# A change to a kernel

A Trainium2 kernel in Tile. Each change is traced through the code before it is run; then its result is given, and at the end why.

## The reference

~~~python
import numpy as np
import jax
import jax.numpy as jnp
def _softmax(x, axis=-1):
    return jax.nn.softmax(x, axis=axis)
def _gelu(x):
    return jax.nn.gelu(x, approximate=True)
def _silu(x):
    return jax.nn.silu(x)
def _sigmoid(x):
    return jax.nn.sigmoid(x)
def _layernorm(x, axis=-1, eps=1e-5):
    m = jnp.mean(x, axis=axis, keepdims=True)
    v = jnp.var(x, axis=axis, keepdims=True)
    return (x - m) / jnp.sqrt(v + eps)
def _scatter_add(tgt, idx, src, axis=0):
    return tgt.at[idx].add(src)
def _segment_sum(src, seg, n):
    return jax.ops.segment_sum(src, seg, n)
kernel_name = 'mk_adj_preln_d1_adj_1024_03d2e8'
def setup_inputs(seed: int = 0):
    np.random.seed(seed)
    _w = jnp.asarray
    def _rec_inputs():
        import jax
        import jax.numpy as jnp
        _gk = jax.random.key(seed)
        x = 7.22e-05 + 1 * jax.random.normal(jax.random.fold_in(_gk, 1), (3327, 1024), jnp.float32)
        _a = jax.random.bernoulli(jax.random.fold_in(_gk, 2), 0.00240457, (3327, 3327))
        _a = jnp.logical_or(_a, jnp.swapaxes(_a, -1, -2))
        _a = jnp.logical_or(_a, jnp.eye(3327, dtype=bool))
        adj = _a.astype(jnp.int32)
        return x, adj
    x, adj = _rec_inputs()
    def _L0_gnn_setup():
        import jax, jax.numpy as jnp
        import numpy as np
        N, D, O = (8192, 1024, 1024)
        key = jax.random.key(seed)
        ks = jax.random.split(key, 6)
        s = 1.0 / np.sqrt(D)
        x = jax.random.normal(ks[0], (N, D), dtype=jnp.float32)
        adj = jax.random.randint(ks[1], (N, N), 0, 2, dtype=jnp.int32)
        Wf = jax.random.normal(ks[2], (D, D), dtype=jnp.float32) * s
        Wg = jax.random.normal(ks[3], (D, D), dtype=jnp.float32) * s
        W = jax.random.normal(ks[4], (D, O), dtype=jnp.float32) * s
        bf = jnp.zeros((D,), dtype=jnp.float32)
        bg = jnp.zeros((D,), dtype=jnp.float32)
        bW = jnp.zeros((O,), dtype=jnp.float32)
        return {'x': x, 'adj': adj, 'Wf': Wf, 'bf': bf, 'Wg': Wg, 'bg': bg, 'W': W, 'bW': bW}
    _L0_gnn_all = _L0_gnn_setup()
    _L0_gnn_in = {k: v for k, v in _L0_gnn_all.items() if k in ('Wf', 'bf', 'Wg', 'bg', 'W', 'bW', )}
    del _L0_gnn_all
    return {
        "x": x,
        "adj": adj,
        "L0_gnn_Wf": _L0_gnn_in["Wf"],
        "L0_gnn_bf": _L0_gnn_in["bf"],
        "L0_gnn_Wg": _L0_gnn_in["Wg"],
        "L0_gnn_bg": _L0_gnn_in["bg"],
        "L0_gnn_W": _L0_gnn_in["W"],
        "L0_gnn_bW": _L0_gnn_in["bW"],
    }
def reference(x, adj, L0_gnn_Wf, L0_gnn_bf, L0_gnn_Wg, L0_gnn_bg, L0_gnn_W, L0_gnn_bW):
    import jax
    import jax.numpy as jnp
    def _L0_gnn_ref(x, adj, Wf, bf, Wg, bg, W, bW):
        import jax, jax.numpy as jnp
        import numpy as np
        N, D, O = (8192, 1024, 1024)
        NEG = jnp.float32(-9000000000000000.0)
        f = x @ Wf + bf
        g = x @ Wg + bg
        e = jax.nn.relu(f @ g.T)
        scores = jnp.where(adj > 0, e, NEG)
        attention = jax.nn.softmax(scores, axis=1)
        x_W = x @ W + bW
        return attention @ x_W
    h = jnp.maximum(_layernorm(x, axis=-1), 0.0)
    x = x + _L0_gnn_ref(h, adj, L0_gnn_Wf, L0_gnn_bf, L0_gnn_Wg, L0_gnn_bg, L0_gnn_W, L0_gnn_bW)
    return x
~~~

## The kernel

This version passes the check below.

~~~python
from contextlib import ExitStack
import concourse.bass as bass
import concourse.tile as tile
from concourse import mybir
from concourse.masks import make_identity
from concourse._compat import with_exitstack
FP = mybir.dt.float32
I32 = mybir.dt.int32
AF = mybir.ActivationFunctionType
ALU = mybir.AluOpType
AX = mybir.AxisListType
PSUM = bass.MemoryType.PSUM
DRAM = bass.MemoryType.DRAM
NEG = -9000000000000000.0
BIG = 3.0e38
EPS = 1e-5
@with_exitstack
def kernel_body(
    ctx: ExitStack,
    tc: tile.TileContext,
    x: bass.AP,
    adj: bass.AP,
    Wf: bass.AP,
    bf: bass.AP,
    Wg: bass.AP,
    bg: bass.AP,
    W: bass.AP,
    bW: bass.AP,
    out: bass.AP,
):
    nc = tc.nc
    N, D = x.shape
    O = W.shape[1]
    P = 128
    CB = 512
    KD = D // P
    NT = (N + P - 1) // P
    NB = (N + CB - 1) // CB
    TPB = CB // P
    OH = O // CB
    R = 2
    def rows(t):
        return min(P, N - t * P)
    def cols(b):
        return min(CB, N - b * CB)
    const = ctx.enter_context(tc.tile_pool(name="const", bufs=1))
    big = ctx.enter_context(tc.tile_pool(name="big", bufs=1))
    dram = ctx.enter_context(tc.tile_pool(name="dram", bufs=1, space=DRAM))
    ident = const.tile([P, P], FP, name="ident")
    make_identity(nc, ident)
    eps = const.tile([P, 1], FP, name="eps")
    nc.gpsimd.memset(eps, EPS)
    bf_sb = const.tile([P, KD], FP, name="bf_sb")
    bg_sb = const.tile([P, KD], FP, name="bg_sb")
    T = [big.tile([P, KD, cols(b)], FP, name=f"T{b}") for b in range(NB)]
    xw_d = [dram.tile([rows(t), O], FP, name=f"xw_d{t}") for t in range(NT)]
    fT_d = [dram.tile([P, KD, rows(t)], FP, name=f"fT_d{t}") for t in range(NT)]
    with tc.tile_pool(name="weights", bufs=2) as wpool:
        def load_weight(w, name):
            w_sb = wpool.tile([P, KD, w.shape[1]], FP, tag="w", name=name)
            for k in range(KD):
                nc.gpsimd.dma_start(w_sb[:, k, :], w[k * P : (k + 1) * P, :])
            return w_sb
        with tc.tile_pool(name="ln", bufs=3) as ln, tc.tile_pool(name="lnc", bufs=1) as lnc, tc.tile_pool(
            name="p_tr", bufs=3, space=PSUM
        ) as p_tr, tc.tile_pool(name="p_xw", bufs=4, space=PSUM) as p_xw:
            bW_sb = lnc.tile([P, O], FP, name="bW_sb")
            def normed_T(t):
                n = rows(t)
                xt = ln.tile([P, D], FP, name="xt")
                nc.sync.dma_start(xt[:n], x[t * P : t * P + n, :])
                st = ln.tile([P, D // CB, 6], FP, name="st")
                for c in range(D // CB):
                    nc.vector.bn_stats(st[:n, c, :], xt[:n, c * CB : (c + 1) * CB])
                mv = ln.tile([P, 2], FP, name="mv")
                nc.vector.bn_aggr(mv[:n], st[:n])
                rstd = ln.tile([P, 1], FP, name="rstd")
                nc.scalar.activation(rstd[:n], mv[:n, 1:2], AF.Sqrt, bias=eps[:n])
                nc.vector.reciprocal(rstd[:n], rstd[:n])
                nc.vector.tensor_scalar(
                    xt[:n], xt[:n], mv[:n, 0:1], rstd[:n], op0=ALU.subtract, op1=ALU.mult
                )
                b, c0 = t // TPB, (t % TPB) * P
                for k0 in range(0, KD, 4):
                    ps = p_tr.tile([P, 4, P], FP, name="ps_tr")
                    for k in range(4):
                        nc.tensor.transpose(
                            ps[:, k, :n], xt[:n, (k0 + k) * P : (k0 + k + 1) * P], ident[:n, :n]
                        )
                    nc.scalar.activation(T[b][:, k0 : k0 + 4, c0 : c0 + n], ps[:, :, :n], AF.Relu)
            def xw_rows(t):
                n = rows(t)
                b, c0 = t // TPB, (t % TPB) * P
                xw = ln.tile([P, O], FP, name="xw")
                for o in range(OH):
                    ps = p_xw.tile([P, CB], FP, name="ps_xw")
                    for k in range(KD):
                        nc.tensor.matmul(
                            ps[:n],
                            T[b][:, k, c0 : c0 + n],
                            W_sb[:, k, o * CB : (o + 1) * CB],
                            start=(k == 0),
                            stop=(k == KD - 1),
                        )
                    nc.vector.tensor_add(
                        xw[:n, o * CB : (o + 1) * CB], ps[:n], bW_sb[:n, o * CB : (o + 1) * CB]
                    )
                nc.sync.dma_start(xw_d[t], xw[:n])
            W_sb = load_weight(W, "W_sb")
            nc.gpsimd.dma_start(bW_sb, bass.AP(tensor=bW.tensor, offset=bW.offset, ap=[[0, P], [1, O]]))
            nc.gpsimd.dma_start(bf_sb, bf.rearrange("(k p) -> p k", p=P))
            nc.gpsimd.dma_start(bg_sb, bg.rearrange("(k p) -> p k", p=P))
            Wf_sb = load_weight(Wf, "Wf_sb")
            normed_T(0)
            for t in range(NT):
                if t + 1 < NT:
                    normed_T(t + 1)
                xw_rows(t)
        with tc.tile_pool(name="stage", bufs=2) as stage, tc.tile_pool(
            name="p_fg", bufs=8, space=PSUM
        ) as p_fg:
            def project_T(b, w_sb, bias):
                n = cols(b)
                s = stage.tile([P, KD, CB], FP, name="s")
                for d in range(KD):
                    ps = p_fg.tile([P, CB], FP, name="ps_fg")
                    for k in range(KD):
                        nc.tensor.matmul(
                            ps[:, :n],
                            w_sb[:, k, d * P : (d + 1) * P],
                            T[b][:, k, :],
                            start=(k == 0),
                            stop=(k == KD - 1),
                        )
                    nc.scalar.activation(s[:, d, :n], ps[:, :n], AF.Identity, bias=bias[:, d : d + 1])
                return s
            for b in range(NB):
                s = project_T(b, Wf_sb, bf_sb)
                for t in range(b * TPB, min(NT, (b + 1) * TPB)):
                    c0 = (t % TPB) * P
                    nc.sync.dma_start(fT_d[t], s[:, :, c0 : c0 + rows(t)])
            Wg_sb = load_weight(Wg, "Wg_sb")
            for b in range(NB):
                s = project_T(b, Wg_sb, bg_sb)
                nc.vector.tensor_copy(T[b], s[:, :, : cols(b)])
    fpool = ctx.enter_context(tc.tile_pool(name="fT", bufs=2))
    spool = ctx.enter_context(tc.tile_pool(name="scores", bufs=2))
    ptpool = ctx.enter_context(tc.tile_pool(name="PT", bufs=1))
    apool = ctx.enter_context(tc.tile_pool(name="adj", bufs=3))
    mpool = ctx.enter_context(tc.tile_pool(name="limit", bufs=2))
    xwpool = ctx.enter_context(tc.tile_pool(name="xw", bufs=4))
    opool = ctx.enter_context(tc.tile_pool(name="res", bufs=2))
    small = ctx.enter_context(tc.tile_pool(name="small", bufs=4))
    p_s = ctx.enter_context(tc.tile_pool(name="p_s", bufs=2, space=PSUM))
    p_t = ctx.enter_context(tc.tile_pool(name="p_t", bufs=2, space=PSUM))
    p_o = ctx.enter_context(tc.tile_pool(name="p_o", bufs=1, space=PSUM))
    def attention(t):
        n = rows(t)
        fT = fpool.tile([P, KD, P], FP, name="fT")
        nc.sync.dma_start(fT[:, :, :n], fT_d[t])
        S = spool.tile([P, N], FP, name="S")
        mx = small.tile([P, NB], FP, name="mx")
        for b in range(NB):
            w = cols(b)
            a = apool.tile([P, CB], I32, name="a")
            nc.gpsimd.dma_start(a[:n, :w], adj[t * P : t * P + n, b * CB : b * CB + w])
            lim = mpool.tile([P, CB], FP, name="lim")
            nc.vector.tensor_scalar(lim[:n, :w], a[:n, :w], 0.0, BIG, op0=ALU.is_gt, op1=ALU.mult)
            nc.vector.tensor_scalar(lim[:n, :w], lim[:n, :w], NEG, None, op0=ALU.add)
            ps = p_s.tile([P, CB], FP, name="ps_s")
            for k in range(KD):
                nc.tensor.matmul(
                    ps[:n, :w], fT[:, k, :n], T[b][:, k, :], start=(k == 0), stop=(k == KD - 1)
                )
            sb = S[:n, b * CB : b * CB + w]
            nc.vector.scalar_tensor_tensor(sb, ps[:n, :w], 0.0, lim[:n, :w], op0=ALU.max, op1=ALU.min)
            nc.vector.tensor_reduce(mx[:n, b : b + 1], sb, AX.X, ALU.max)
        nmx = small.tile([P, 1], FP, name="nmx")
        nc.vector.tensor_reduce(nmx[:n], mx[:n], AX.X, ALU.max, negate=True)
        rs = small.tile([P, 1], FP, name="rs")
        nc.scalar.activation(S[:n], S[:n], AF.Exp, bias=nmx[:n], accum_out=rs[:n])
        nc.vector.reciprocal(rs[:n], rs[:n])
        return S, rs
    def transpose(t, S, PT):
        n = rows(t)
        c0 = (t % R) * P
        for g, j0 in enumerate(range(0, NT, 4)):
            js = range(j0, min(NT, j0 + 4))
            ps = p_t.tile([P, 4, P], FP, name="ps_t")
            for j in js:
                nc.tensor.transpose(
                    ps[: rows(j), j - j0, :n], S[:n, j * P : j * P + rows(j)], ident[:n, :n]
                )
            full = sum(rows(j) == P for j in js)
            for m, i0, i1 in ((P, 0, full), (rows(js[-1]), full, len(js))):
                if i1 > i0:
                    to, of = PT[:m, j0 + i0 : j0 + i1, c0 : c0 + n], ps[:m, i0:i1, :n]
                    if g % 2:
                        nc.scalar.copy(to, of)
                    else:
                        nc.vector.tensor_copy(to, of)
    def output(ts, PT, rss):
        acc = {
            (t, o): p_o.tile([P, CB], FP, name=f"acc{t % R}_{o}") for t in ts for o in range(OH)
        }
        for j in range(NT):
            m = rows(j)
            xw = xwpool.tile([P, O], FP, name="xw2")
            nc.sync.dma_start(xw[:m], xw_d[j])
            for t in ts:
                n = rows(t)
                c0 = (t % R) * P
                for o in range(OH):
                    nc.tensor.matmul(
                        acc[t, o][:n],
                        PT[:m, j, c0 : c0 + n],
                        xw[:m, o * CB : (o + 1) * CB],
                        start=(j == 0),
                        stop=(j == NT - 1),
                    )
        for t in ts:
            n = rows(t)
            r = opool.tile([P, O], FP, name="r")
            nc.gpsimd.dma_start(r[:n], x[t * P : t * P + n, :])
            for o in range(OH):
                ro = r[:n, o * CB : (o + 1) * CB]
                nc.vector.scalar_tensor_tensor(
                    ro, acc[t, o][:n], rss[t][:n], ro, op0=ALU.mult, op1=ALU.add
                )
            nc.gpsimd.dma_start(out[t * P : t * P + n, :], r[:n])
    S, rss = {}, {}
    PT = None
    for t in range(NT + 1):
        if t < NT:
            S[t], rss[t] = attention(t)
        if t:
            u = t - 1
            if u % R == 0:
                PT = ptpool.tile([P, NT, R * P], FP, name="PT")
            transpose(u, S[u], PT)
            if u % R == R - 1 or u == NT - 1:
                output(range(u - u % R, u + 1), PT, rss)
_INS = [
    "x", "adj", "L0_gnn_Wf", "L0_gnn_bf", "L0_gnn_Wg", "L0_gnn_bg", "L0_gnn_W", "L0_gnn_bW",
]
def kernel(**inputs):
    import numpy as _np
    import concourse.bacc as _bacc
    import concourse.tile as _tile
    from concourse import mybir as _mybir
    from concourse.bass_utils import run_bass_kernel_spmd as _run
    nc = _bacc.Bacc("TRN2", target_bir_lowering=False, num_devices=1)
    arrays, args = {}, []
    for name in _INS:
        a = _np.ascontiguousarray(inputs[name])
        arrays[f"in_{name}_dram"] = a
        args.append(nc.dram_tensor(f"in_{name}_dram", a.shape, _mybir.dt.from_np(a.dtype), kind="ExternalInput").ap())
    x = arrays["in_x_dram"]
    args.append(nc.dram_tensor("out_0_dram", x.shape, _mybir.dt.from_np(x.dtype), kind="ExternalOutput").ap())
    with _tile.TileContext(nc) as tc:
        kernel_body(tc, *args)
    r = _run(nc, [arrays], core_ids=[0])
    return r.results[0]["out_0_dram"]
~~~

## The check

Each version is built for the chip and then run in the instruction-level simulator with its race detector on. The run must end, and the outputs must be finite and agree with the reference within bounds. A version can fail by a data race, a semaphore race, a deadlock, NaN or inf, wrong values, a read of memory that it has not written, or a refusal by the build. The simulator fills memory that was never written with NaN and refuses most reads of bytes that still belong to an earlier tile. Tile gives a tile its slot at its first write; tiles of one tag take their slots in the order in which the code first writes them, while other ready work may be reordered; a deadlock over slots is found when the kernel is built.

## Change 1, to the kernel above

~~~diff
--- before.py
+++ after.py
@@ -2,7 +2,7 @@
 import concourse.bass as bass
 import concourse.tile as tile
 from concourse import mybir
-from concourse.masks import make_identity
+from concourse.masks import make_identity, make_upper_triangular
 from concourse._compat import with_exitstack
 FP = mybir.dt.float32
 I32 = mybir.dt.int32
@@ -14,8 +14,15 @@
 NEG = -9000000000000000.0
 BIG = 3.0e38
 EPS = 1e-5
+BF = mybir.dt.bfloat16
+SEG = 16
+KM = 40
+NBIN = 64
+CAPS = [37, 25, 23, 22, 21, 21, 20, 20, 19, 19, 18, 18, 17, 17, 17, 16, 16, 15, 15, 15, 14, 14, 13, 13, 12, 11]
+ONE_CHUNK = 20
+AHEAD = 3
 @with_exitstack
-def kernel_body(
+def dense_path(
     ctx: ExitStack,
     tc: tile.TileContext,
     x: bass.AP,
@@ -240,6 +247,409 @@
             transpose(u, S[u], PT)
             if u % R == R - 1 or u == NT - 1:
                 output(range(u - u % R, u + 1), PT, rss)
+@with_exitstack
+def edge_path(ctx: ExitStack, tc: tile.TileContext, x, adj, Wf, bf, Wg, bg, W, bW, out, flag):
+    nc = tc.nc
+    N, D = x.shape
+    O = W.shape[1]
+    P = 128
+    CB = 512
+    KD = D // P
+    NT = (N + P - 1) // P
+    OH = O // CB
+    SW = -(-N // SEG)
+    PW = KM + 2
+    def rows(t):
+        return min(P, N - t * P)
+    const = ctx.enter_context(tc.tile_pool(name="const", bufs=1))
+    wts = ctx.enter_context(tc.tile_pool(name="wts", bufs=1))
+    dram = ctx.enter_context(tc.tile_pool(name="dram", bufs=1, space=DRAM))
+    hd = dram.tile([N, D], FP, name="hd")
+    pd = dram.tile([N, PW], I32, name="pd")
+    ident = const.tile([P, P], FP, name="ident")
+    make_identity(nc, ident)
+    eps = const.tile([P, 1], FP, name="eps")
+    nc.gpsimd.memset(eps, EPS)
+    iotak = const.tile([P, KM], FP, name="iotak")
+    nc.gpsimd.iota(iotak, pattern=[[1, KM]], base=0, channel_multiplier=0, allow_small_or_imprecise_dtypes=True)
+    ones3 = const.tile([3, P], BF, name="ones3")
+    nc.gpsimd.memset(ones3, 1.0)
+    sel3 = const.tile([3, 3], FP, name="sel3")
+    make_identity(nc, sel3)
+    bads = const.tile([P, NT + 2], FP, name="bads")
+    nc.gpsimd.memset(bads, 0.0)
+    A_sb = wts.tile([P, KD, D], FP, name="A_sb")
+    u_sb = wts.tile([P, D], FP, name="u_sb")
+    c_sb = wts.tile([P, 1], FP, name="c_sb")
+    v3 = wts.tile([3, D], BF, name="v3")
+    bW3 = wts.tile([3, O], BF, name="bW3")
+    def split3(pool, to, of):
+        n = of.shape[1]
+        rest = pool.tile([3, n], FP, name="rest")
+        nc.vector.tensor_copy(rest, of)
+        part = pool.tile([3, n], BF, name="part")
+        acc = pool.tile([3, n], FP, name="part_acc")
+        for i in range(3):
+            nc.vector.tensor_copy(part, rest)
+            if i == 0:
+                nc.vector.tensor_scalar(acc, part, sel3[:, 0:1], None, op0=ALU.mult)
+            else:
+                nc.vector.scalar_tensor_tensor(acc, part, sel3[:, i : i + 1], acc, op0=ALU.mult, op1=ALU.add)
+            if i < 2:
+                nc.vector.tensor_sub(rest, rest, part)
+        nc.vector.tensor_copy(to, acc)
+    with ExitStack() as part1:
+        pool1 = lambda name, bufs, **kw: part1.enter_context(tc.tile_pool(name=name, bufs=bufs, **kw))
+        c1 = pool1("c1", 1)
+        wrow = pool1("wrow", 2)
+        wT = pool1("wT", 2)
+        ln = pool1("ln", 3)
+        apool = pool1("adj", 2)
+        kpool = pool1("key", 2)
+        cpool = pool1("cand", 2)
+        p_tr = pool1("p_tr", 2, space=PSUM)
+        p_mm = pool1("p_mm", 2, space=PSUM)
+        p_small = pool1("p_small", 2, space=PSUM)
+        iotaj = c1.tile([P, N], FP, name="iotaj")
+        nc.gpsimd.iota(iotaj, pattern=[[1, N]], base=1, channel_multiplier=0, allow_small_or_imprecise_dtypes=True)
+        iotad = c1.tile([P, NBIN], FP, name="iotad")
+        nc.gpsimd.iota(iotad, pattern=[[1, NBIN]], base=0, channel_multiplier=0, allow_small_or_imprecise_dtypes=True)
+        tri = c1.tile([P, P], BF, name="tri")
+        make_upper_triangular(nc, tri, val=1.0, diag=False)
+        onesb = c1.tile([P, P], BF, name="onesb")
+        nc.gpsimd.memset(onesb, 1.0)
+        onesd = c1.tile([P, NBIN], FP, name="onesd")
+        nc.gpsimd.memset(onesd, 1.0)
+        pay = c1.tile([P, NT, PW], I32, name="pay")
+        nc.gpsimd.iota(pay[:, :, KM : KM + 1], pattern=[[P, NT], [0, 1]], base=0, channel_multiplier=1)
+        deg = c1.tile([P, NT], FP, name="deg")
+        cnt = c1.tile([P, NT], FP, name="cnt")
+        rp = c1.tile([P, NT], FP, name="rp")
+        oh = c1.tile([P, NT, NBIN], BF, name="oh")
+        nc.gpsimd.memset(deg, 1.0)
+        nc.gpsimd.memset(cnt, 1.0)
+        nc.gpsimd.memset(rp, 0.0)
+        nc.gpsimd.memset(oh[:, NT - 1, :], 0.0)
+        def normed(t):
+            n = rows(t)
+            xt = ln.tile([P, D], FP, name="xt")
+            nc.sync.dma_start(xt[:n], x[t * P : t * P + n, :])
+            st = ln.tile([P, D // CB, 6], FP, name="st")
+            for c in range(D // CB):
+                nc.vector.bn_stats(st[:n, c, :], xt[:n, c * CB : (c + 1) * CB])
+            mv = ln.tile([P, 2], FP, name="mv")
+            nc.vector.bn_aggr(mv[:n], st[:n])
+            rstd = ln.tile([P, 1], FP, name="rstd")
+            nc.scalar.activation(rstd[:n], mv[:n, 1:2], AF.Sqrt, bias=eps[:n])
+            nc.vector.reciprocal(rstd[:n], rstd[:n])
+            nmr = ln.tile([P, 1], FP, name="nmr")
+            nc.vector.scalar_tensor_tensor(nmr[:n], mv[:n, 0:1], -1.0, rstd[:n], op0=ALU.mult, op1=ALU.mult)
+            nc.scalar.activation(xt[:n], xt[:n], AF.Relu, bias=nmr[:n], scale=rstd[:n])
+            nc.sync.dma_start(hd[t * P : t * P + n, :], xt[:n])
+        cum = {}
+        def edges(t):
+            n = rows(t)
+            a = apool.tile([P, N], I32, name="a")
+            nc.sync.dma_start(a[:n], adj[t * P : t * P + n, :])
+            r = kpool.tile([P, N], FP, name="r")
+            nc.scalar.activation(r[:n], a[:n], AF.Relu, accum_out=deg[:n, t : t + 1])
+            nc.gpsimd.tensor_mul(r[:n], r[:n], iotaj[:n])
+            cand = cpool.tile([P, SEG * 8], FP, name="cand")
+            for s in range(SEG):
+                nc.vector.max(cand[:n, s * 8 : s * 8 + 8], r[:n, s * SW : min(N, (s + 1) * SW)])
+            pos = cpool.tile([P, SEG * 8], BF, name="pos")
+            nc.vector.tensor_scalar(
+                pos[:n], cand[:n], 0.0, None, op0=ALU.is_gt, op1=ALU.add, accum_out=cnt[:n, t : t + 1]
+            )
+            lst = cpool.tile([P, KM], FP, name="lst")
+            for i in range(0, KM, 8):
+                nc.vector.max(lst[:n, i : i + 8], cand[:n])
+                if i + 8 < KM:
+                    nc.vector.match_replace(cand[:n], lst[:n, i : i + 8], cand[:n], 0.0)
+            nc.vector.tensor_scalar(lst[:n], lst[:n], float(N), 1.0, op0=ALU.min, op1=ALU.max)
+            nc.vector.tensor_scalar(pay[:n, t, :KM], lst[:n], -1.0, None, op0=ALU.add)
+            dg = cpool.tile([P, 1], FP, name="dg")
+            nc.vector.tensor_scalar(dg[:n], deg[:n, t : t + 1], float(NBIN - 1), None, op0=ALU.min)
+            nc.vector.tensor_copy(pay[:n, t, KM + 1 : KM + 2], dg[:n])
+            nc.vector.tensor_scalar(oh[:n, t, :], iotad[:n], dg[:n], None, op0=ALU.is_equal)
+            ps = p_small.tile([P, NBIN], FP, name="ps_pre")
+            nc.tensor.matmul(ps, tri, oh[:, t, :], start=True, stop=(t == 0))
+            new = cpool.tile([P, NBIN], BF, name="cum")
+            if t:
+                nc.tensor.matmul(ps, onesb, cum[t - 1], start=False, stop=True)
+                nc.vector.tensor_add(new, cum[t - 1], oh[:, t, :])
+            else:
+                nc.vector.tensor_copy(new, oh[:, t, :])
+            cum[t] = new
+            hit = cpool.tile([P, NBIN], FP, name="hit")
+            nc.vector.scalar_tensor_tensor(
+                hit[:n], ps[:n], 1.0, oh[:n, t, :], op0=ALU.mult, op1=ALU.mult, accum_out=rp[:n, t : t + 1]
+            )
+        def transposed(to, of):
+            for g in range(0, KD, 4):
+                ps = p_tr.tile([P, 4, P], FP, name="ps_tr")
+                for k in range(4):
+                    nc.tensor.transpose(ps[:, k, :], of[:, (g + k) * P : (g + k + 1) * P], ident)
+                nc.scalar.copy(to[:, g : g + 4, :], ps)
+        WgT = c1.tile([P, KD, D], FP, name="WgT")
+        bfT = c1.tile([P, KD], FP, name="bfT")
+        bgT = c1.tile([P, KD], FP, name="bgT")
+        bgr = c1.tile([P, KD, P], FP, name="bgr")
+        nc.gpsimd.dma_start(bfT, bf.rearrange("(k p) -> p k", p=P))
+        nc.gpsimd.dma_start(bgT, bg.rearrange("(k p) -> p k", p=P))
+        nc.vector.tensor_copy(bgr, bgT[:, :, None].to_broadcast([P, KD, P]))
+        def load_Wg(c):
+            wr = wrow.tile([P, D], FP, name="wr")
+            nc.sync.dma_start(wr, Wg[c * P : (c + 1) * P, :])
+            transposed(WgT[:, :, c * P : (c + 1) * P], wr)
+        def make_A(c):
+            wr = wrow.tile([P, D], FP, name="wr")
+            nc.sync.dma_start(wr, Wf[c * P : (c + 1) * P, :])
+            WfT = wT.tile([P, KD, P], FP, name="WfT")
+            transposed(WfT, wr)
+            for o in range(OH):
+                ps = p_mm.tile([P, CB], FP, name="ps_A")
+                for k in range(KD):
+                    nc.tensor.matmul(
+                        ps, WfT[:, k, :], WgT[:, k, o * CB : (o + 1) * CB], start=(k == 0), stop=(k == KD - 1)
+                    )
+                nc.scalar.copy(A_sb[:, c, o * CB : (o + 1) * CB], ps)
+            ps = p_small.tile([P, P], FP, name="ps_u")
+            for k in range(KD):
+                nc.tensor.matmul(ps, bgr[:, k, :], WfT[:, k, :], start=(k == 0), stop=(k == KD - 1))
+            nc.scalar.copy(u_sb[:, c * P : (c + 1) * P], ps)
+        def make_rows():
+            bf3 = c1.tile([P, KD, 3], FP, name="bf3")
+            nc.vector.tensor_copy(bf3, bfT[:, :, None].to_broadcast([P, KD, 3]))
+            bWf = c1.tile([3, O], FP, name="bWf")
+            nc.gpsimd.dma_start(bWf, bass.AP(tensor=bW.tensor, offset=bW.offset, ap=[[0, 3], [1, O]]))
+            for o in range(OH):
+                ps = p_mm.tile([P, CB], FP, name="ps_A")
+                for k in range(KD):
+                    nc.tensor.matmul(
+                        ps[:3], bf3[:, k, :], WgT[:, k, o * CB : (o + 1) * CB], start=(k == 0), stop=(k == KD - 1)
+                    )
+                split3(c1, v3[:, o * CB : (o + 1) * CB], ps[:3])
+                split3(c1, bW3[:, o * CB : (o + 1) * CB], bWf[:, o * CB : (o + 1) * CB])
+            ps = p_small.tile([P, P], FP, name="ps_u")
+            for k in range(KD):
+                nc.tensor.matmul(ps[:, 0:1], bgr[:, k, :], bfT[:, k : k + 1], start=(k == 0), stop=(k == KD - 1))
+            nc.scalar.copy(c_sb, ps[:, 0:1])
+        for t in range(NT):
+            edges(t)
+            normed(t)
+            if t < KD:
+                load_Wg(t)
+            elif t < 2 * KD:
+                make_A(t - KD)
+            elif t == 2 * KD:
+                make_rows()
+        ps = p_small.tile([P, NBIN], FP, name="ps_pre")
+        nc.tensor.matmul(ps, onesb, cum[NT - 1], start=True, stop=True)
+        incl = c1.tile([P, NBIN], FP, name="incl")
+        nc.vector.tensor_tensor_scan(incl, onesd, ps, 0.0, op0=ALU.mult, op1=ALU.add)
+        nc.vector.tensor_scalar(incl, incl, -1.0, float(N), op0=ALU.mult, op1=ALU.add)
+        above = kpool.tile([P, N], FP, name="r")[:, : NT * NBIN].rearrange("p (t d) -> p t d", d=NBIN)
+        nc.vector.tensor_mul(above, oh, incl[:, None, :].to_broadcast([P, NT, NBIN]))
+        rank = c1.tile([P, NT], FP, name="rank")
+        nc.vector.tensor_reduce(rank, above, AX.X, ALU.add)
+        ranki = c1.tile([P, NT], I32, name="ranki")
+        nc.vector.tensor_add(ranki, rank, rp)
+        for t in range(NT):
+            n = rows(t)
+            ins = nc.gpsimd.indirect_dma_start(
+                out=pd[:, :],
+                out_offset=bass.IndirectOffsetOnAxis(ap=ranki[:n, t : t + 1], axis=0),
+                in_=pay[:n, t, :],
+                in_offset=None,
+            )
+            tc.declare_no_dep(ins.ins, group="ranked", reason="other rows")
+            tc.add_to_no_dep_group("ranked", ins.ins)
+        ne = c1.tile([P, NT], FP, name="ne")
+        nc.vector.tensor_tensor(ne, deg, cnt, op=ALU.not_equal)
+        nc.vector.tensor_reduce(bads[:, NT : NT + 1], ne, AX.X, ALU.max)
+        nc.vector.tensor_scalar(ne, deg, 1.0, None, op0=ALU.is_lt)
+        nc.vector.tensor_reduce(bads[:, NT + 1 : NT + 2], ne, AX.X, ALU.max)
+    W_sb = ctx.enter_context(tc.tile_pool(name="W", bufs=1)).tile([P, KD, O], FP, name="W_sb")
+    nc.sync.dma_start(W_sb, W.rearrange("(k p) o -> p k o", p=P))
+    psp = ctx.enter_context(tc.tile_pool(name="ps", bufs=3))
+    gpool = ctx.enter_context(tc.tile_pool(name="G", bufs=23))
+    hpool = ctx.enter_context(tc.tile_pool(name="hp", bufs=2))
+    hTpool = ctx.enter_context(tc.tile_pool(name="hT", bufs=1))
+    ypool = ctx.enter_context(tc.tile_pool(name="y", bufs=2))
+    yTpool = ctx.enter_context(tc.tile_pool(name="yT", bufs=1))
+    xpool = ctx.enter_context(tc.tile_pool(name="xp", bufs=2))
+    jpool = ctx.enter_context(tc.tile_pool(name="junk", bufs=1))
+    small = ctx.enter_context(tc.tile_pool(name="small", bufs=3))
+    p_q = ctx.enter_context(tc.tile_pool(name="p_q", bufs=2, space=PSUM))
+    p_t = ctx.enter_context(tc.tile_pool(name="p_t", bufs=2, space=PSUM))
+    p_o = ctx.enter_context(tc.tile_pool(name="p_o", bufs=2, space=PSUM))
+    def gather(to, table, idx):
+        nc.gpsimd.indirect_dma_start(
+            out=to,
+            out_offset=None,
+            in_=table,
+            in_offset=bass.IndirectOffsetOnAxis(ap=idx, axis=0),
+        )
+    def transposed2(to, of, n):
+        for g in range(0, KD, 4):
+            ps = p_t.tile([P, 4, P], FP, name="ps_t")
+            for k in range(4):
+                nc.tensor.transpose(ps[:, k, :n], of[:n, (g + k) * P : (g + k + 1) * P], ident[:n, :n])
+            nc.scalar.copy(to[:, g : g + 4, :n], ps[:, :, :n])
+    def times(pool, name, lT, w_sb, b3, n):
+        halves = []
+        for o in range(OH):
+            ps = pool.tile([P, CB], FP, name=f"{name}{o if pool is p_q else ''}")
+            for k in range(KD):
+                nc.tensor.matmul(ps[:n], lT[:, k, :n], w_sb[:, k, o * CB : (o + 1) * CB], start=(k == 0), stop=False)
+            nc.tensor.matmul(ps[:n], ones3[:, :n], b3[:, o * CB : (o + 1) * CB], start=False, stop=True)
+            halves.append(ps)
+        return halves
+    st = {}
+    def prepare(s):
+        n = rows(s)
+        e = st[s] = {"n": n}
+        pi = e["pi"] = psp.tile([P, PW], I32, name="pi")
+        nc.sync.dma_start(pi[:n], pd[s * P : s * P + n, :])
+        hp = hpool.tile([P, D], FP, name="hp")
+        gather(hp[:n], hd[:, :], pi[:n, KM : KM + 1])
+        hT = hTpool.tile([P, KD, P], FP, name="hT")
+        transposed2(hT, hp, n)
+        q = p_q.tile([P, D], FP, name="q")
+        for o in range(OH):
+            qo = q[:n, o * CB : (o + 1) * CB]
+            for k in range(KD):
+                nc.tensor.matmul(qo, hT[:, k, :n], A_sb[:, k, o * CB : (o + 1) * CB], start=(k == 0), stop=False)
+            nc.tensor.matmul(qo, ones3[:, :n], v3[:, o * CB : (o + 1) * CB], start=False, stop=True)
+        e["q"] = q
+        df = small.tile([P, 1], FP, name="df")
+        nc.vector.tensor_copy(df[:n], pi[:n, KM + 1 : KM + 2])
+        nc.vector.tensor_scalar(bads[:n, s : s + 1], df[:n], float(CAPS[s]), None, op0=ALU.is_gt)
+        mask = e["mask"] = small.tile([P, KM], FP, name="mask")
+        nc.vector.tensor_scalar(mask[:n], iotak[:n], df[:n], NEG, op0=ALU.is_ge, op1=ALU.mult)
+        junk = jpool.tile([P, D], BF, name="junk")
+        ci = e["ci"] = small.tile([P, 1], FP, name="ci")
+        nc.vector.tensor_tensor_reduce(
+            junk[:n], hp[:n], u_sb[:n], 1.0, c_sb[:n], op0=ALU.mult, op1=ALU.add, accum_out=ci[:n]
+        )
+        e["sc"] = small.tile([P, KM], FP, name="sc")
+    G = {}
+    def dot(s, k):
+        e = st[s]
+        n = e["n"]
+        g = G[s, k] = gpool.tile([P, D], FP, name="G")
+        gather(g[:n], hd[:, :], e["pi"][:n, k : k + 1])
+        junk = jpool.tile([P, D], BF, name="junk")
+        nc.vector.tensor_tensor_reduce(
+            junk[:n], g[:n], e["q"][:n], 1.0, e["ci"][:n], op0=ALU.mult, op1=ALU.add,
+            accum_out=e["sc"][:n, k : k + 1],
+        )
+    def softmax(s, k0, k1, last):
+        e = st[s]
+        n = e["n"]
+        sc = e["sc"][:n, k0:k1]
+        nc.vector.scalar_tensor_tensor(sc, sc, 0.0, e["mask"][:n, k0:k1], op0=ALU.max, op1=ALU.add)
+        nm = small.tile([P, 1], FP, name="nm")
+        nc.vector.tensor_reduce(nm[:n], sc, AX.X, ALU.max, negate=True)
+        if k0:
+            nc.vector.tensor_tensor(nm[:n], nm[:n], e["nm"][:n], op=ALU.min)
+        l = small.tile([P, 1], FP, name="l")
+        nc.scalar.activation(sc, sc, AF.Exp, bias=nm[:n], accum_out=l[:n])
+        if k0:
+            al = small.tile([P, 1], FP, name="al")
+            nc.scalar.activation(al[:n], e["nm"][:n], AF.Exp, bias=nm[:n], scale=-1.0)
+            nc.vector.scalar_tensor_tensor(l[:n], e["l"][:n], al[:n], l[:n], op0=ALU.mult, op1=ALU.add)
+            nc.scalar.activation(e["y"][:n], e["y"][:n], AF.Copy, scale=al[:n])
+        e["nm"], e["l"] = nm, l
+        if last:
+            rs = e["rs"] = small.tile([P, 1], FP, name="rs")
+            nc.vector.reciprocal(rs[:n], l[:n])
+            if not k0:
+                nc.vector.tensor_scalar(sc, sc, rs[:n], None, op0=ALU.mult)
+    def combine(s, k0, k1, last):
+        e = st[s]
+        n = e["n"]
+        if not k0:
+            e["y"] = ypool.tile([P, D], FP, name="y")
+        y = e["y"][:n]
+        for k in range(k0, k1):
+            p = e["sc"][:n, k : k + 1]
+            if k == 0:
+                nc.scalar.activation(y, G[s, k][:n], AF.Copy, scale=p)
+            else:
+                nc.vector.scalar_tensor_tensor(y, G[s, k][:n], p, y, op0=ALU.mult, op1=ALU.add)
+        if last and k0:
+            nc.scalar.activation(y, y, AF.Copy, scale=e["rs"][:n])
+    def project(s):
+        e = st[s]
+        n = e["n"]
+        e["xp"] = xpool.tile([P, D], FP, name="xp")
+        gather(e["xp"][:n], x[:, :], e["pi"][:n, KM : KM + 1])
+        yT = yTpool.tile([P, KD, P], FP, name="yT")
+        transposed2(yT, e["y"], n)
+        e["o"] = []
+        for o in range(OH):
+            ps = p_o.tile([P, CB], FP, name="ps_o")
+            for k in range(KD):
+                nc.tensor.matmul(ps[:n], yT[:, k, :n], W_sb[:, k, o * CB : (o + 1) * CB], start=(k == 0), stop=False)
+            nc.tensor.matmul(ps[:n], ones3[:, :n], bW3[:, o * CB : (o + 1) * CB], start=False, stop=True)
+            e["o"].append(ps)
+    def finish(s):
+        e = st[s]
+        n = e["n"]
+        for o in range(OH):
+            xo = e["xp"][:n, o * CB : (o + 1) * CB]
+            nc.vector.tensor_add(xo, e["o"][o][:n], xo)
+        ins = nc.gpsimd.indirect_dma_start(
+            out=out[:, :],
+            out_offset=bass.IndirectOffsetOnAxis(ap=e["pi"][:n, KM : KM + 1], axis=0),
+            in_=e["xp"][:n],
+            in_offset=None,
+        )
+        tc.declare_no_dep(ins.ins, group="results", reason="other rows")
+        tc.add_to_no_dep_group("results", ins.ins)
+    units = []
+    for s, cap in enumerate(CAPS):
+        half = (cap + 1) // 2
+        units += [(s, 0, half), (s, half, cap)] if cap > ONE_CHUNK else [(s, 0, cap)]
+    done = set()
+    def dots(s, ks):
+        for k in ks:
+            if (s, k) not in done:
+                done.add((s, k))
+                dot(s, k)
+    prepare(0)
+    for i, (s, k0, k1) in enumerate(units):
+        if not k0 and s + 1 < NT:
+            prepare(s + 1)
+        last = k1 == CAPS[s]
+        dots(s, range(k0, k1))
+        if not k0 and s:
+            finish(s - 1)
+        softmax(s, k0, k1, last)
+        if i + 1 < len(units):
+            s2, a, b = units[i + 1]
+            dots(s2, range(a, min(b, a + AHEAD)))
+        combine(s, k0, k1, last)
+        if last:
+            project(s)
+    finish(NT - 1)
+    bad = small.tile([P, 1], FP, name="bad")
+    nc.vector.tensor_reduce(bad, bads, AX.X, ALU.max)
+    onesf = small.tile([P, P], FP, name="onesf")
+    nc.vector.memset(onesf, 1.0)
+    ps = p_o.tile([P, CB], FP, name="ps_o")
+    nc.tensor.matmul(ps[0:1, 0:1], bad, onesf[:, 0:1], start=True, stop=True)
+    nc.vector.tensor_copy(flag[0:1, 0:1], ps[0:1, 0:1])
+def kernel_body(tc: tile.TileContext, x, adj, Wf, bf, Wg, bg, W, bW, out):
+    nc = tc.nc
+    with tc.tile_pool(name="flag", bufs=1) as fpool:
+        flag = fpool.tile([1, 1], I32, name="flag")
+        edge_path(tc, x, adj, Wf, bf, Wg, bg, W, bW, out, flag)
+        bad = nc.values_load(flag[0:1, 0:1], min_val=0, max_val=1 << 20)
+        with tc.If(bad > 0):
+            dense_path(tc, x, adj, Wf, bf, Wg, bg, W, bW, out)
 _INS = [
     "x", "adj", "L0_gnn_Wf", "L0_gnn_bf", "L0_gnn_Wg", "L0_gnn_bg", "L0_gnn_W", "L0_gnn_bW",
 ]
~~~

### Trace

1. Hunks in order.
- Import of `make_upper_triangular`; constants `SEG=16`, `KM=40`, `NBIN=64`, `CAPS` (26 entries), `ONE_CHUNK=20`, `AHEAD=3`; old body renamed `dense_path`.
- `edge_path` part 1: DRAM `hd`, `pd`; SBUF pools `const`, `wts`, `c1`, `wrow`, `wT`, `ln`, `adj`, `key`, `cand`; PSUM `p_tr`, `p_mm`, `p_small` (tags `ps_pre`, `ps_u`); scatter to `pd`.
- Part 2: pools `W`, `ps`, `G` (23 slots), `hp`, `hT`, `y`, `yT`, `xp`, `junk`, `small`; PSUM `p_q`, `p_t`, `p_o`; gathers; scatter to `out`.
- New `kernel_body`: `flag`, `values_load`, `tc.If` around `dense_path`.

2. Shapes. N=3327, NT=26, `rows(25)=127`, SW=208; the last segment is 3120..3326. 26 tiles match 26 caps, and the largest cap, 37, is below KM=40.

3. PSUM banks. Part 1: `ps_tr` 2, `ps_A` 2, `ps_pre` 2, `ps_u` 2, total 8. Part 2: `q` is 4 KiB, 2 banks × 2 = 4, `ps_t` 2, `ps_o` 2, total 8. Each `qo` is one bank with its own `start=(k == 0)`. `times` is never called. The banks fit exactly.

4. SBUF in part 1, bytes per partition.
- `const` about 1.6 KiB; `wts` 32768+4096+32+2048+2048 = 40992.
- `c1`: `iotaj` 13308, `pay` 4368, `oh` 3328, `WgT` 32768, `bgr` 4096, `bWf` 4096, `rest`/`part`/`part_acc` 5120, small tiles about 2200, total about 69300.
- `wrow` 8192, `wT` 8192, `ln` about 12700, `adj` 26624, `key` 26624, `cand` about 2700.
- Sum about 197000 B = 192.4 KiB, against roughly 208 KiB usable in the Trainium skill, page SBUF — State Buffer. It fits.

5. SBUF in part 2, where the margin is small. With each tile rounded to 32 B:
- `const` 512+32+160+256+32+128 = 1120; `wts` 40992; `W_sb` 32768; `pi` 3×192 = 576.
- `G` 23×4096 = 94208; `hp` 8192; `hT` 4096; `y` 8192; `yT` 4096; `xp` 8192; `junk` 2048.
- `small` 3×(7×32 + 160 + 160 + 512) = 3168; `flag` 32.
- Total 207680 B against about 212,800 B, leaving about 5,100 B. Rounding to 128 B instead adds about 2.5 KiB and still fits.

6. Are unwritten rows read at t=25? `oh[:, t, :]` is read on 128 partitions by the `tri` matmul and the `cum` add. `memset(oh[:, NT - 1, :], 0.0)` covers partition 127, and `deg`, `cnt`, `rp`, `bads` are memset in full. `pay[:, :, KM:KM+1]` comes from the iota, and the scatter reads only `[:n]`. `above` takes 26×64 = 1664 columns, all written before the reduce. Partition 127 of the last tile has `deg=cnt=1`, so `ne` raises no flag.

7. Slots of `cum` (2 slots). At t, `new` is written while `cum[t-1]` is read; `cum[t-2]` was last read at t−1. After the loop `cum[25]` is still live for the total. Counts in `cum` are at most 26 per partition, exact in bf16. Two slots suffice.

8. Is `ranki` a permutation? `incl` becomes N minus the count of rows with degree ≤ d, which is the number with larger degree. `rp` adds earlier tiles (`onesb @ cum`) and the strict triangle within the tile. The body of `make_upper_triangular` is not printed; either strict orientation numbers the same-degree rows of a tile uniquely. Ranks cover 0..3326 once each, so every row of `pd` is written once and the `declare_no_dep` group `ranked` touches disjoint rows. The same holds for `results`, whose indices are the node ids in `pi[:, KM]`. Each scatter also joins only its own group, so the reads of `pd` in `prepare` remain ordinary dependencies.

9. Edge lists. `r = relu(a)·(j+1)` gives distinct positive keys. Mean degree is about 2×0.0024×3327+1 ≈ 17, near 1 per segment, so more than 8 in one segment is rare; that case gives `cnt != deg` and sets the flag. `lst` is sorted descending; zero padding is clamped to 1, so index 0, in bounds. `mask` adds NEG for k ≥ df. The self loop makes k=0 valid on every row, so the first-chunk maximum is finite.

10. The algebra. f_i·g_j = h_i A h_j + h_i·u + v·h_j + c, with A = Wf Wgᵀ, u = Wf bg, v = Wg bf. `make_A` contracts `WfT[:, k, :]` with `WgT[:, k, ...]` over the output index. All eight `load_Wg` (t=0..7) precede `make_A` (t=8..15). `q = hA + v`, and `ci` seeds each dot. attention @ (hW + bW) = yW + bW because the weights sum to 1. The biases are zero, so `split3` yields zeros.

11. Online softmax, second chunk. `nm = min(new, old)` is the larger maximum. `al = exp(-nm_old + nm_new)` = exp(m_old − m_new) ≤ 1. A row with df ≤ half has an all-masked second chunk: `nm` keeps the old value, exp gives 0, `al=1`. `nm` and `l` have 3 slots, with two live. One-chunk units scale `sc` by `rs` in `softmax`, two-chunk units scale `y` in `combine`; each is normalised once.

12. Can `G` deadlock? The live tiles are the current unit plus 3 ahead, written before `combine` releases anything. s=0: 19+3 = 22. s=1: 13+3. s=6 and s=7 (cap 20, one chunk): 20+3 = 23, exactly the 23 slots. The ahead dots come before `combine` in the code, and their slots are unused or were freed by an earlier unit's `combine`, so no wait points forward.

13. Other slot rings.
- `q` (2): `prepare(s+1)` needs `q[s-1]` free; its last dot precedes unit (s,0).
- `pi` (3): `prepare(s+1)` has s−1, s and s+1 live, since `finish(s - 1)` follows. s−2 finished one tile earlier.
- `mask`, `ci`, `sc`: 3 slots, at most three live.
- `ps_o` (2): `finish(s - 1)` reads both before `project(s)`. The last `ps` follows `finish(25)`.
- `xp`, `y` (2): released by `finish` and `project`.
None forms a cycle.

14. Legality.
- `dot` has one PSUM tensor input (`q`), and the scan and the `hit` op have one each, within the one-input rule of the Trainium skill, page PSUM — Partial Sum Buffer.
- `q[:n]` is read across two banks in one instruction, which the Trainium skill, page Advanced Engine Details and Errata, allows on trn2.
- GpSimd ops touch SBUF only, and indirect DMAs come from GpSimd with equal dtypes.
- bf16 `junk` and `pos` have fp32 `accum_out`. An fp32 group closed by a bf16 `ones3` matmul still accumulates in fp32 PSUM.
- Whether the builder accepts these forms is decided by lines not printed.

15. The fallback. `bads[:n, s]` flags any sorted tile above its cap. `bad` times ones gives a count of at most 128. If it is positive, `dense_path` rewrites all of `out` in pools opened after the `edge_path` pools close; otherwise the edge result stands.

16. Weighing. No certain fault was found. The riskiest new access is the `G` ring at s=6,7, closed by `bufs=23` equalling 20+3. Next are the scatters, closed by the permutation in step 8. Remaining risk lies in a builder refusal of a new instruction form or the 5 KiB margin. The forecast is a pass.

Verdict before the run: it passes the check (chance of passing: 62 in 100).

### Result

The version passed the check. It also gave the right result on a Trainium2 chip.

## Why change 1 passed

A near version read memory that it had not written, or went out of bounds:

~~~text
RuntimeError: Attempt to read data for sbuf tensor pay_135 (id: 23) accessed memory that's partially uninitialized
~~~

From that version to this one:

~~~diff
--- before.py
+++ after.py
@@ -259,5 +259,5 @@
     OH = O // CB
     SW = -(-N // SEG)
-    PW = 44
+    PW = KM + 2
     def rows(t):
         return min(P, N - t * P)
~~~

The near version broke at the row width of `pay`. Three writers fill each row: `pay[:n, t, :KM]` takes columns 0 to 39, the iota into `pay[:, :, KM : KM + 1]` takes column 40, and `pay[:n, t, KM + 1 : KM + 2]` takes column 41. The scatter into `pd` reads the whole row, `in_=pay[:n, t, :]`. `PW = KM + 2` makes that row 42 wide, exactly the written columns. The `:n` keeps out partition 127 of the last tile, where only column 40 was written.

The near version had `PW = 44`. Columns 42 and 43 then had no writer, and `pay` has no memset. The message names `pay_135` as partially uninitialized but no instruction. The scatter is the only instruction in the code that reads `pay`, so it is the read refused. The rule comes from the message: the access pattern that a DMA reads in SBUF may cover only bytes already written.

With width 44 the two extra words would travel into `pd` and `pi`, where no later line uses a column above 41. The values on a chip would likely be unaffected; no chip run of that version is shown. The passing version has its own chip run, with the right result.

The trace in hindsight. Step 6 covered the deciding tile only in part: it checked column 40 and the `[:n]` rows of `pay`, but never counted `PW` = 42 against the written columns. Steps 8 and 12 (rank permutation, 20+3 = 23 slots of `G`) recount correctly. Two byte counts in the trace are off, though both fits still hold: step 4 puts `const` at about 1.6 KiB where step 5 counts 1120 B, and rounding every tile of step 5 to 128 B adds about 3.2 KiB, not 2.5 KiB. 

Step 8 rested on the unprinted `make_upper_triangular` and assumed that `declare_no_dep` spares the later reads of `pd`; step 14 left builder acceptance to unprinted lines. The pass settles the build, the SBUF fit and the slot rings for these inputs. It does not show whether `dense_path` executed or which path produced `out`. Step 16 ranked `G` riskiest, whereas the near failure lay in `pay`.

To carry over. When a tile is filled column range by column range by several instructions and then moved whole by one DMA, add up the written ranges and compare them with the tile's declared width, and do the same for rows on a partial last tile.
